# A change to a kernel

A Trainium2 kernel in raw Bass. Each change is traced through the code before it is run; then its result is given, and at the end why.

## The inputs

From the reference program:

~~~python
kernel_name = 'mk_early_fusion_d1_tok_img768_r4_755968'
~~~

The reference program's inputs, by name, type and shape:

~~~text
x: float32 [32, 64, 64, 3]
txt: float32 [32, 32, 192]
L0_tok_W: float32 [768, 192]
L0_tok_b: float32 [192]
L0_tok_pos_emb: float32 [16, 192]
L0_attn_Wq: float32 [192, 192]
L0_attn_bq: float32 [192]
L0_attn_Wk: float32 [192, 192]
L0_attn_bk: float32 [192]
L0_attn_Wv: float32 [192, 192]
L0_attn_bv: float32 [192]
L0_attn_Wo: float32 [192, 192]
L0_attn_bo: float32 [192]
L0_ffn_gate_w: float32 [8, 192]
L0_ffn_w13: float32 [8, 1024, 192]
L0_ffn_w2: float32 [8, 192, 512]
L0_ffn_norm_w: float32 [8, 192]
~~~

## The kernel

This version passes the check below. Parts that the changes do not touch are left out, as marked.

~~~python
from contextlib import ExitStack
import numpy as np
import concourse.bass as bass
from concourse import mybir
F32 = mybir.dt.float32
F32R = mybir.dt.float32r
BF16 = mybir.dt.bfloat16
U32 = mybir.dt.uint32
ALU = mybir.AluOpType
ACT = mybir.ActivationFunctionType
AX = mybir.AxisListType
P = 128
B, IMG, PATCH, CH = 32, 64, 16, 3
NPATCH = (IMG // PATCH) ** 2
PDIM = PATCH * PATCH * CH
PK = PDIM // P
NTXT = 32
S = NPATCH + NTXT
D = 192
D0, D1 = P, D - P
HEADS, HD = 12, 16
N = B * S
HALF = 64
GROUPS = 4
GT = 3
GP = 4
NT = GROUPS * GT
NPAIR = GROUPS * GP
GTOK = GT * P
E, H = 8, 512
MH = H // P
CAP = -(-5 * 2 * N // (4 * E))
CC, CR = 4, CAP // 4
ROW = D + E + 2
W_COL, ID_COL, RMS_COL = D, D + E, D + E + 1
SPP = E * CAP // P
FAR = 1.0e5
LN_EPS, RMS_EPS = 1e-5, 1e-6
assert CAP == 480 and N == 1536 and GTOK == 2 * S * GP
ORDER = [0, 2, 1, 3, 8, 10, 4, 6, 5, 7, 9, 11]
VCOLS = np.concatenate([np.arange(h * HD, (h + 1) * HD) for h in ORDER])
SCATTERED = {5: (0,), 6: (1,), 7: (2,), 9: (3,), 10: (4,), 11: (5,), 13: (6, 7), 14: (8,), 15: (9,), 16: (11,)}
BATCHES = [(0, 1, 2), (3, 4, 5), (6, 7, 8), (9,), (10,), (11,)]
EXP0, POW0 = 0, E
IDS0 = POW0 + 3
SPARE0 = IDS0 + NT
SMALL = SPARE0 + SPP
def shape_constants():
    c = {}
    half = D // 2
    inv = (1.0 / np.float32(10000.0) ** (np.arange(half, dtype=np.float32) * np.float32(2.0) / np.float32(D))).astype(np.float32)
    ang = (np.arange(S, dtype=np.float32)[:, None] * inv[None, :]).astype(np.float32)
    cos, sin = np.cos(ang), np.sin(ang)
    cos2 = np.repeat(cos, 2, axis=1)
    sin2 = np.stack([-sin, sin], axis=-1).reshape(S, D)
    rope = np.zeros((P, GT, 2, D), np.float32)
    for i in range(GT):
        at = (np.arange(P) + i * P) % S
        rope[:, i, 0] = cos2[at]
        rope[:, i, 1] = sin2[at]
    c["rope"] = rope.reshape(P, -1)
    mask = np.zeros((P, S), np.float32)
    for lo in (0, HALF):
        mask[lo:lo + S] = np.where(np.tril(np.ones((S, S), bool)), 0.0, -1.0e30)
    c["mask"] = mask
    experts = np.tile(np.arange(E, dtype=np.float32), (P, 1))
# ... lines 67 to 73 left out
def front(j):
    i, g = j % GP, j // GP
    first = GT * g
    xt = {0: first + 2, 2: first + 3, 3: first + 4}.get(i)
    qk = xt
    qkt = {0: first + 1, 1: first + 2, 3: first + 3}.get(i)
    keep = lambda t: t if t is not None and 0 <= t < NT else None
    return keep(xt), keep(qk), keep(qkt)
def projected(j):
    i, g = j % GP, j // GP
    t = {2: GT * g, 3: GT * g + 1, 0: GT * g - 1}.get(i)
    return t if t is not None and 0 <= t < NT else None
def last_tile(j):
    return GT * (j // GP) + min(j % GP, GT - 1)
def pairs_for(t):
    return GP * (t // GT) + t % GT + 2
def build(nc, patches, hinit, posb, tokb, tokw, wqkg, wv, wo, wot, gate, w13, w2, normw,
          rope, mask, small, order, ident, out):
    slots = nc.dram_tensor("slots", (E * CAP, ROW), F32, kind="Internal").ap()
    with ExitStack() as ctx:
        def sb(name, shape, dt=F32):
            return ctx.enter_context(nc.sbuf_tensor(name, shape, dt))
        def sem(name):
            return ctx.enter_context(nc.semaphore(name))
        idle_sb = sb("idle_sb", [P, 512], BF16)
        ident_sb = sb("ident_sb", [P, P])
        rope_sb = sb("rope_sb", [P, GT, 2, D])
        mask_sb = sb("mask_sb", [P, S])
# ... lines 102 to 113 left out
        wqkg0_sb = sb("wqkg0_sb", [P, 2 * D + E])
        wqkg1_sb = sb("wqkg1_sb", [D1 + 1, 2 * D + E])
        wv0_sb = sb("wv0_sb", [P, D])
        wv1_sb = sb("wv1_sb", [D1 + 1, D])
        wo0_sb = sb("wo0_sb", [P, D + E])
        wo1_sb = sb("wo1_sb", [D1 + 1, D + E])
        wot0_sb = sb("wot0_sb", [P, D + 1])
        wot1_sb = sb("wot1_sb", [D1, D + 1])
        gate_sb = sb("gate_sb", [P, 2, E])
        gatec_sb = sb("gatec_sb", [P, 2, E])
        early = sb("early", [P, PK * B * NPATCH])
        patch_sb = early[:, :].rearrange("p (k n) -> p k n", k=PK)
        rawa_sb = early[:, 0:2 * H]
        rawb_sb = early[:, 2 * H:4 * H]
        blank = sb("blank", [P, SPP * ROW])
        zero_sb = blank[:, :].rearrange("p (a r) -> p a r", r=ROW)
        hT = blank[:, 0:MH * CAP].rearrange("p (m c) -> p m c", m=MH)
        sg = blank[:, MH * CAP:(MH + 2) * CAP].rearrange("p (m c) -> p m c", m=2)
        o0 = (MH + 2) * CAP
        xw = blank[0:CR, o0:o0 + CC * D].rearrange("p (c d) -> p c d", c=CC)
        yw = blank[0:CR, o0 + CC * D:o0 + 2 * CC * D].rearrange("p (c d) -> p c d", c=CC)
        zn = blank[0:CR, o0 + 2 * CC * D:o0 + 2 * CC * D + CC * 2 * P].rearrange("p (c d) -> p c d", c=CC)
        keys = sb("keys", [P, max(4 * 2 * GTOK, E * CC * ROW)])
        kbd = keys[:, 0:4 * 2 * GTOK].rearrange("p (a b j k) -> p a b j k", a=2, b=2, j=2)
        zs = keys[0:CR, 0:E * CC * ROW].rearrange("p (e c r) -> p e c r", e=E, c=CC)
        h_all = sb("h_all", [P, NT, D])
        stats = sb("stats", [P, GT, 6])
        mv = sb("mv", [P, NT, 2])
        ve1 = sb("ve1", [P, NT])
        rstd1 = sb("rstd1", [P, NT])
        std1 = sb("std1", [P, NT])
        xn = sb("xn", [P, D])
        xT0 = sb("xT0", [P, 2, GTOK])
        xT1 = sb("xT1", [D1 + 1, 2, GTOK])
        rc = sb("rc", [P, 2 * D])
        rs = sb("rs", [P, 2 * D])
        qp = sb("qp", [P, 416])
        kk = sb("kk", [P, 2 * P])
        qT = sb("qT", [P, 2, 3, GTOK])
        vbd = sb("vbd", [P, 2, 2, HEADS // 2, 2, HD + 1])
        sm = sb("sm", [P, HEADS * S])
        mx = sb("mx", [P, HEADS])
        pr = sb("pr", [P, 2, HEADS, HALF])
        pT = sb("pT", [P, 2, HEADS // 2, P])
        rden = sb("rden", [P, HEADS])
        att = sb("att", [P, D])
        oT0 = sb("oT0", [P, 2, GTOK])
        oT1 = sb("oT1", [D1 + 1, 2, GTOK])
        st2 = sb("st2", [P, 6])
        mv2 = sb("mv2", [P, 2, 2])
        vp = sb("vp", [P, 2, 2])
        pw = sb("pw", [P, NT, 2])
        rows = sb("rows", [P, NT, ROW])
        gx = sb("gx", [P, NT, E])
        lg = sb("lg", [P, NT, E])
        top = sb("top", [P, NT, E])
        choice = sb("choice", [P, NT, E], U32)
        chosen = sb("chosen", [P, GT, 2])
        hot = sb("hot", [P, GT, 2, E])
        hots = sb("hots", [P, GT, E], BF16)
        count = sb("count", [P, E])
        pos = sb("pos", [P, GT, E])
        posk = sb("posk", [P, GT, 2, E])
        pk = sb("pk", [P, GT * 2])
        base = sb("base", [P, GT * 2])
        over = sb("over", [P, GT * 2])
        gapd = sb("gapd", [P, GT])
        ratio = sb("ratio", [P, GT])
        total = sb("total", [P, GT])
        wts = sb("wts", [P, GT, 2])
        wk = sb("wk", [P, GT, 2, E])
        slot = sb("slot", [P, NT * 2], U32)
        wah = sb("wah", [P, 2, 2 * H], F32R)
        wal = sb("wal", [P, 2, 2 * H], F32R)
        wbh = sb("wbh", [P, 2, 2 * H], F32R)
        wbl = sb("wbl", [P, 2, 2 * H], F32R)
        w2_sb = sb("w2_sb", [P, 2, MH, D])
# ... lines 191 to 196 left out
        sc = [ctx.enter_context(nc.psum_tensor(f"scores{i}", [P, 2, 512], F32)) for i in range(2)]
        b4 = ctx.enter_context(nc.psum_tensor("bank4", [P, 512], F32))
        b5 = ctx.enter_context(nc.psum_tensor("bank5", [P, 512], F32))
        b6 = ctx.enter_context(nc.psum_tensor("bank6", [P, 512], F32))
        b7 = ctx.enter_context(nc.psum_tensor("bank7", [P, 512], F32))
        up_bank = [sc[0][:, 0, :], sc[0][:, 1, :], sc[1][:, 0, :], sc[1][:, 1, :]]
        s_idle = sem("idle_operand_ready")
        s_patch = sem("patches_in"); s_patch_rest = sem("other_patches_in")
# ... lines 205 to 229 left out
        s_sc = sem("scores"); s_mx = sem("maximum_ready"); s_sh = sem("scores_shifted"); s_exp = sem("exp_ready")
        s_pt = sem("probs_turned"); s_pT = sem("pT_ready")
        s_pv = sem("values_product"); s_den = sem("denominator"); s_att = sem("attention_ready")
        s_ot = sem("attention_turned"); s_oT = sem("oT_ready"); s_proj = sem("projection")
        s_res = sem("residual_added"); s_lg = sem("logits_ready"); sC = sem("vector_step_C"); s_st2 = sem("statistics2"); s_diff = sem("logit_difference"); s_asg = sem("assign_step")
        s_vp2 = sem("variance2_ready"); s_pw = sem("rstd2_rms_ready"); s_row = sem("row_ready")
# ... lines 236 to 248 left out
        def parts(e, m):
            return (slice(0, CAP // 2), slice(CAP // 2, CAP)) if (e, m) == (E - 1, MH - 1) else (slice(0, CAP),)
        def place_patches(queue, batches):
            hg = h_all[:, :, :].rearrange("p (g t) d -> p g t d", t=GT)
            for b in batches:
                at = b * S
                queue.dma_start(hg[at % P:at % P + NPATCH, 1:GROUPS, at // P, :],
                                ptok_sb[b * NPATCH:(b + 1) * NPATCH, 1:GROUPS, :]).then_inc(s_ptok_in, 16)
        @block.sync
        def _(sp):
# ... lines 259 to 273 left out
            sp.dma_start(nw0_sb[:, :], normw[0:P, :]).then_inc(s_nw[0], 16)
            for n, lo in enumerate((0, D1)):
                sp.dma_start(nw1_sb[lo:lo + D1, :], normw[P:D, :]).then_inc(s_nw[1 + n], 16)
            sp.wait_ge(s_ptok, GROUPS)
            sp.wait_ge(s_h, 16)
# ... lines 279 to 282 left out
            def load_w13(e):
                at = s_raw[e % 2]
                sp.dma_start(rawa_sb, w13[e * D:e * D + P, :]).then_inc(at, 16)
                for lo in (0, D1):
                    sp.dma_start(rawb_sb[lo:lo + D1, :], w13[e * D + P:(e + 1) * D, :]).then_inc(at, 16)
            def load_w2(e):
                sp.dma_start(w2_sb[:, e % 2, :, :],
                             w2[e * H:(e + 1) * H, :].rearrange("(m p) d -> p m d", p=P)).then_inc(s_w2[e % 2], 16)
# ... lines 291 to 293 left out
            ho = out[0:N, :].rearrange("(t p) d -> p t d", p=P)
            def residual(lo, hi):
                sp.wait_ge(s_row, 2 * hi)
                sp.dma_start(ho[:, lo:hi, :], h_all[:, lo:hi, :]).then_inc(s_h_out, 16)
            def load_rows(e):
                sp.dma_start(zs[:, e, :, :],
                             slots[e * CAP:(e + 1) * CAP, :].rearrange("(c p) r -> p c r", p=CR)).then_inc(s_zs[e], 16)
# ... lines 301 to 317 left out
        def _(pe):
            def stay_warm(n, bank):
                for _ in range(n):
                    pe.matmul(bank[:, :], idle_sb[:, 0:P], idle_sb[:, :], start=True, stop=True)
            def patch_product(g, bank):
                for k in range(PK):
                    mm = pe.matmul(bank[:, 0:D], patch_sb[:, k, g * P:(g + 1) * P], tokw_sb[:, k, :],
                                   start=(k == 0), stop=(k == PK - 1))
                mm.then_inc(s_pe_tok, 1)
            def turn_x(t, bank):
                pe.wait_ge(s_xn, t + 1)
                pe.transpose(bank[:, 0:P], xn[:, 0:D0], ident_sb[:, :])
                pe.transpose(bank[0:D1, P:2 * P], xn[:, D0:D], ident_sb[:, :]).then_inc(s_xt, 1)
            def qk_product(t):
                pe.wait_ge(s_xT, t + 1)
                if t >= 1:
                    pe.wait_ge(s_qT, t)
                g, lo = (t // GT) % 2, (t % GT) * P
                pe.matmul(b4[:, 0:2 * D + E], xT0[:, g, lo:lo + P], wqkg0_sb[:, :], start=True, stop=False)
                pe.matmul(b4[:, 0:2 * D + E], xT1[:, g, lo:lo + P], wqkg1_sb[:, :], start=False, stop=True).then_inc(s_qkp, 1)
            def turn_qk(t):
                pe.wait_ge(s_k, t + 1)
                if t >= 1:
                    pe.wait_ge(s_kbd, 4 * t)
                for n in range(2):
                    mm = pe.transpose(b7[:, n * P:(n + 1) * P], kk[:, n * P:(n + 1) * P], ident_sb[:, :])
                mm.then_inc(s_kt, 1)
                pe.wait_ge(s_q, t + 1)
                for n in range(3):
                    mm = pe.transpose(b4[:, n * P:(n + 1) * P], qp[:, n * P:(n + 1) * P], ident_sb[:, :])
                mm.then_inc(s_qt, 1)
            def v_product(j):
                pe.wait_ge(s_xT, last_tile(j) + 1)
                if j >= 1:
                    pe.wait_ge(s_v, 4 * j)
                g, lo = (j // GP) % 2, (j % GP) * 2 * S
                for x, w, first in ((xT0, wv0_sb, True), (xT1, wv1_sb, False)):
                    for two in range(2):
                        mm = pe.matmul(b5[two * HALF:two * HALF + S, 0:D], x[:, g, lo + two * S:lo + (two + 1) * S],
                                       w[:, :], start=first, stop=not first)
                mm.then_inc(s_vp, 1)
            def scores(j):
                pe.wait_ge(s_qT, last_tile(j) + 1)
                pe.wait_ge(s_kbd, 4 * (last_tile(j) + 1))
                if j >= 2:
                    pe.wait_ge(s_pT, 2 * (j - 1))
                bank = sc[j % 2]
                g, at = (j // GP) % 2, (j % GP) * 2 * S
                causal = maskb_sb[:, :].unsqueeze(1)
                for r in range(2):
                    for lo in (0, HALF):
                        at64 = r * HALF
                        pe.matmul(bank[lo:lo + HALF, r, 0:6 * S], identb_sb[at64:at64 + HALF, at64:at64 + HALF],
                                  causal[at64:at64 + HALF].to_broadcast([HALF, 6, S]), start=True, stop=False)
                for n in range(3):
                    for two in range(2):
                        for r in range(2):
                            lo, at64, cols = two * HALF, r * HALF, slice(at + two * S, at + (two + 1) * S)
                            mm = pe.matmul(bank[lo:lo + S, r, 2 * n * S:2 * (n + 1) * S], qT[at64:at64 + HALF, g, n, cols],
                                           kbd[at64:at64 + HALF, g, n // 2, :, cols], start=False, stop=(n == 2))
                mm.then_inc(s_sc, 1)
            def turn_probs(j):
                pe.wait_ge(s_exp, j + 1)
                for p in range(HEADS // 2):
                    mm = pe.transpose(sc[j % 2][:, p // 3, (p % 3) * P:(p % 3 + 1) * P],
                                      pr[:, j % 2, 2 * p:2 * p + 2, :].rearrange("p a b -> p (a b)"), ident_sb[:, :])
                    if p % 3 == 2:
                        mm.then_inc(s_pt, 1)
            def values(j):
                pe.wait_ge(s_pT, 2 * (j + 1))
                pe.wait_ge(s_v, 4 * (j + 1))
                if j >= 1:
                    pe.wait_ge(s_oT, j)
                else:
                    pe.wait_ge(s_wogc, 2)
                t = projected(j)
                if t is not None:
                    pe.wait_ge(s_lg, t + 1)
                w = 2 * (HD + 1)
                for p in range(HEADS // 2):
                    for two in range(2):
                        lo = two * HALF
                        mm = pe.matmul(b6[lo:lo + HALF, p * w:(p + 1) * w], pT[:, j % 2, p, lo:lo + HALF],
                                       vbd[:, j % 2, two, p, :, :].rearrange("p a b -> p (a b)"), start=True, stop=True)
                mm.then_inc(s_pv, 1)
            def turn_attention(j):
                pe.wait_ge(s_att, j + 1)
                pe.transpose(b6[:, 0:P], att[:, 0:D0], ident_sb[:, :])
                pe.transpose(b6[0:D1, P:2 * P], att[:, D0:D], ident_sb[:, :]).then_inc(s_ot, 1)
            def project(t):
                pe.wait_ge(s_oT, pairs_for(t))
                g, lo = (t // GT) % 2, (t % GT) * P
                pe.matmul(b6[:, 0:D + E], oT0[:, g, lo:lo + P], wo0_sb[:, :], start=True, stop=False)
                pe.matmul(b6[:, 0:D + E], oT1[:, g, lo:lo + P], wo1_sb[:, :], start=False, stop=True).then_inc(s_proj, 1)
            def positions(b, bank):
                pe.wait_ge(s_hots, b + 1)
                if b == 0:
                    pe.wait_ge(s_before, 1)
                n = len(BATCHES[b])
                for i in range(n):
                    for q in range(i):
                        pe.matmul(bank[:, i * E:(i + 1) * E], every_sb[:, :], hots[:, q, :], start=(q == 0), stop=False)
                    pe.matmul(bank[:, i * E:(i + 1) * E], before_sb[:, :], hots[:, i, :], start=(i == 0), stop=True)
                for q in range(n):
                    mm = pe.matmul(bank[:, n * E:(n + 1) * E], every_sb[:, :], hots[:, q, :], start=(q == 0), stop=(q == n - 1))
                mm.then_inc(s_pos, 1)
            pe.wait_ge(s_idle, 1)
            stay_warm(10, b6)
            pe.wait_ge(s_patch, 16)
            pe.wait_ge(s_tokw, 16)
            patch_product(0, b7)
            pe.wait_ge(s_ptok, 1)
            pe.wait_ge(s_place, 1)
            for t in range(GT):
                pe.matmul(sc[t // 2][:, t % 2, 0:D], place_sb[:, t * P:(t + 1) * P], ptok_sb[:, 0, :],
                          start=True, stop=True).then_inc(s_placed, 1)
            stay_warm(5, b6)
            turn_x(0, b7)
            pe.wait_ge(s_wqkg[0], 16)
            pe.wait_ge(s_wqkg[1], 16)
            stay_warm(2, b6)
            pe.wait_ge(s_ready, 1)
            qk_product(0)
            turn_x(1, b5)
            pe.wait_ge(s_patch_rest, 16)
            patch_product(1, sc[1][:, 1, :])
            turn_qk(0)
            qk_product(1)
            def centre_gate():
                for n in range(2):
                    pe.wait_ge(s_gatew[n], 16)
                pe.matmul(sc[1][:, 0, 0:E], mean_sb[:, :], gate_sb[:, 0, :], start=True, stop=False)
                pe.matmul(sc[1][:, 0, 0:E], mean_sb[0:D1, :], gate_sb[0:D1, 1, :], start=False, stop=True).then_inc(s_gmean, 1)
            def gate_behind_output():
                for n in range(2):
                    pe.wait_ge(s_wot[n], 16)
                for n, (w, cols) in enumerate(((P, slice(0, P)), (D1 + 1, slice(P, D + 1)))):
                    o = b6[0:w, n * E:(n + 1) * E]
                    pe.matmul(o, wot0_sb[:, cols], gatec_sb[:, 0, :], start=True, stop=False)
                    mm = pe.matmul(o, wot1_sb[:, cols], gatec_sb[0:D1, 1, :], start=False, stop=True)
                mm.then_inc(s_wog, 1)
            pe.wait_ge(s_maskb, 1)
            for j in range(NPAIR + 1):
# ... lines 461 to 468 left out
                if j == 0:
                    patch_product(2, b6)
                if j == 1:
                    gate_behind_output()
# ... lines 473 to 504 left out
                if j == 0:
                    centre_gate()
                    patch_product(3, sc[1][:, 1, :])
                t = projected(j)
                if t is not None:
# ... lines 510 to 512 left out
            def turn(e):
                pe.wait_ge(s_zn, e + 1)
                if e >= 1:
                    pe.wait_ge(s_z, 2 * e)
                for n, bank in enumerate((b4, b5)):
                    for c in range(CC):
                        mm = pe.transpose(bank[:, c * CR:(c + 1) * CR], zn[:, c, n * P:(n + 1) * P],
                                          ident_sb[0:CR, 0:CR])
                    mm.then_inc(s_zt, 1)
            def expert(e):
                par = e % 2
                pe.wait_ge(s_wl, 2 * (e + 1))
                pe.wait_ge(s_zh, 2 * e + 1)
                for m in range(MH):
# ... lines 527 to 529 left out
                    for r in range(2):
# ... lines 531 to 539 left out
                        pe.matmul(o, wbh[:, par, cols], z1[:, par, :], start=False, stop=False)
                        mm = pe.matmul(o, wbl[:, par, cols], z1[:, par, :], start=False, stop=True)
                    mm.then_inc(s_up, 1)
                if e + 1 < E:
                    turn(e + 1)
                pe.wait_ge(s_w2[par], 16 * (e // 2 + 1))
                def down(c, parts, o):
                    for m in parts:
                        mm = pe.matmul(o, hT[:, m, c * CR:(c + 1) * CR], w2_sb[:, par, m, :],
                                       start=(m == 0), stop=(m == MH - 1))
                    return mm
                if e + 1 < E:
                    for c, parts in ((0, (0, 1, 2)), (2, (0, 1, 2)), (0, (3,)), (2, (3,)),
# ... lines 553 to 557 left out
                        if parts[0] == 0 and c % 2 == 0 and e >= 1:
                            pe.wait_ge(s_yw, CC * (e - 1) + c + 2)
                        mm = down(c, parts, (b6, b7)[c // 2][0:CR, (c % 2) * D:(c % 2 + 1) * D])
                        if c % 2 == 1:
                            mm.then_inc(s_down, 1)
                else:
                    banks = (b6, b7, b4, b5)
                    pe.wait_ge(s_yw, CC * e)
                    pe.wait_ge(s_z, 2 * E)
                    for c in range(CC):
                        pe.wait_ge(s_hT, MH * e + (3 if c < 2 else MH + 1))
                        for m in range(MH):
                            if c < 2 and m == MH - 1:
                                pe.wait_ge(s_hT, MH * (e + 1))
                            mm = pe.matmul(banks[c][0:CR, 0:D], hT[:, m, c * CR:(c + 1) * CR], w2_sb[:, par, m, :],
                                           start=(m == 0), stop=(m == MH - 1))
                        mm.then_inc(s_down, 1)
            stay_warm(28, up_bank[0])
            pe.wait_ge(s_disp, 32 * NT + 16)
# ... lines 577 to 581 left out
        def _(act):
            act.dma_start(tokw_sb[:, :, :], tokw).then_inc(s_tokw, 16)
            act.dma_start(ident_sb[:, :], ident).then_inc(s_ident, 16)
            act.dma_start(posb_sb[:, :], posb).then_inc(s_posb, 16)
            act.dma_start(tokb_sb[:, :], tokb).then_inc(s_tokb, 16)
# ... lines 587 to 589 left out
            act.dma_start(gate_sb[:, 0, :], gate[0:P, :]).then_inc(s_gatew[0], 16)
            act.dma_start(gate_sb[0:D1, 1, :], gate[P:D, :]).then_inc(s_gatew[1], 16)
            act.dma_start(orderf_sb[:, :], order).then_inc(s_order, 16)
            def copy_x(t, bank):
                g, lo = (t // GT) % 2, (t % GT) * P
                act.wait_ge(s_xt, t + 1)
                act.copy(xT0[:, g, lo:lo + P], bank[:, 0:P])
                act.copy(xT1[0:D1, g, lo:lo + P], bank[0:D1, P:2 * P]).then_inc(s_xT, 1)
            def copy_q(t):
                g, lo = (t // GT) % 2, (t % GT) * P
                act.wait_ge(s_qt, t + 1)
                act.copy(qT[:, g, :, lo:lo + P], b4[:, 0:3 * P].rearrange("p (n k) -> p n k", n=3)).then_inc(s_qT, 1)
            def copy_k(t):
                g, lo = (t // GT) % 2, (t % GT) * P
                act.wait_ge(s_kt, t + 1)
                for n in range(4):
                    act.copy(kbd[32 * n:32 * n + 32, g, :, n % 2, lo:lo + P],
                             b7[32 * n:32 * n + 32, 0:2 * P].rearrange("p (b k) -> p b k", b=2)).then_inc(s_kbd, 1)
            def copy_v(j):
                act.wait_ge(s_vp, j + 1)
                if j >= 2:
                    act.wait_ge(s_pv, j - 1)
                for two in range(2):
                    for odd in range(2):
                        row, lo = two * HALF, odd * HALF
                        act.copy(vbd[lo:lo + S, j % 2, two, :, odd, 0:HD],
                                 b5[row:row + S, 0:D].rearrange("p (a b d) -> p a b d", b=2, d=HD)[:, :, odd, :]).then_inc(s_v, 1)
            def exponent(j):
                act.wait_ge(s_sh, j + 1)
                if j >= 2:
                    act.wait_ge(s_pt, 2 * (j - 1))
                act.activation(pr[:, j % 2, :, 0:S], sm[:, :].rearrange("p (h k) -> p h k", k=S), ACT.Exp,
                               scale=HD ** -0.5).then_inc(s_exp, 1)
            def copy_probs(j):
                if j >= 2:
                    act.wait_ge(s_pv, j - 1)
                for r in range(2):
                    act.wait_ge(s_pt, 2 * j + r + 1)
                    act.copy(pT[:, j % 2, 3 * r:3 * r + 3, :].rearrange("p a b -> p (a b)"),
                             sc[j % 2][:, r, 0:3 * P]).then_inc(s_pT, 1)
            def copy_attention(j):
                g, lo = (j // GP) % 2, (j % GP) * 2 * S
                act.wait_ge(s_ot, j + 1)
                for o, rows_, at in ((oT0, P, 0), (oT1, D1, P)):
                    ins = act.copy(o[0:rows_, g, lo:lo + 2 * S].rearrange("p (a b) -> p a b", a=2),
                                   b6[0:rows_, at:at + P].rearrange("p (a b) -> p a b", a=2)[:, :, 0:S])
                ins.then_inc(s_oT, 1)
            def weight(b):
                n = len(BATCHES[b])
                act.wait_ge(s_gap, b + 1)
                act.activation(ratio[:, 0:n], gapd[:, 0:n], ACT.Exp).then_inc(s_ratio, 1)
            def split_high(e, n):
                par = e % 2
                if n == 0:
                    act.wait_ge(s_raw[par], 48 * (e // 2 + 1))
                if e >= 2 and n == 0:
                    act.wait_ge(s_up, MH * (e - 1))
                act.copy((wah, wbh)[n][:, par, :], (rawa_sb, rawb_sb)[n]).then_inc(s_wh, 1)
            act.wait_ge(s_ident, 16)
            act.copy(identb_sb[:, :], ident_sb[:, :])
            act.wait_ge(s_mask, 16)
            act.copy(maskb_sb[:, :], mask_sb[:, :]).then_inc(s_maskb, 1)
            copy_x(0, b7)
            copy_x(1, b5)
            act.wait_ge(s_kzero, 1)
            copy_q(0)
            copy_k(0)
            for j in range(NPAIR + 1):
                i = j % GP
                xt, qk, qkt = front(j)
                back = j >= 1
                if j == 1:
                    for n, w in enumerate((P, D1 + 1)):
                        act.wait_ge(s_wo[n], 16)
                        act.wait_ge(s_wog, 1)
                        act.copy((wo0_sb, wo1_sb)[n][:, D:D + E], b6[0:w, n * E:(n + 1) * E]).then_inc(s_wogc, 1)
                if back:
                    copy_probs(j - 1)
                if xt is not None:
# ... lines 669 to 695 left out
            def prepare(e):
                par = e % 2
                act.wait_ge(s_zt, 2 * e + 1)
                if e >= 2:
                    act.wait_ge(s_up, MH * (e - 1))
                act.mul(z0h[:, par, :], b4[:, 0:CAP], nw0_sb[:, e:e + 1]).then_inc(s_zh, 1)
                act.wait_ge(s_zt, 2 * e + 2)
                act.mul(z1[:, par, :], b5[:, 0:CAP], nw1_sb[:, e:e + 1]).then_inc(s_zh, 1)
            def weigh_x(e):
                act.wait_ge(s_zs[e], 16)
                if e >= 1:
                    act.wait_ge(s_yw, CC * e)
                for c in range(CC):
                    ins = act.mul(xw[:, c, :], zs[:, e, c, 0:D], zs[:, e, c, W_COL + e:W_COL + e + 1])
                ins.then_inc(s_xw, 1)
# ... lines 711 to 727 left out
        def _(dve):
            dve.memset(idle_sb[:, :], 0.0).then_inc(s_idle, 1)
            dve.memset(place_sb[:, :], 0.0).then_inc(s_pre, 1)
            dve.memset(xT1[D1:D1 + 1, :, :], 1.0)
            dve.memset(oT1[D1:D1 + 1, :, :], 1.0)
            dve.memset(qp[:, :], 0.0)
            dve.memset(vbd[:, :, :, :, :, :], 0.0).then_inc(s_pre, 1)
            dve.memset(count[:, :], 0.0)
            dve.memset(mean_sb[:, :], 1.0 / D)
            dve.memset(every_sb[:, :], 1.0)
            dve.memset(pr[:, :, :, :], 0.0).then_inc(s_ready, 1)
            dve.wait_ge(s_pre, 2)
            dve.memset(vbd[0:HALF, :, :, :, 0, HD:HD + 1], 1.0)
            dve.memset(vbd[HALF:P, :, :, :, 1, HD:HD + 1], 1.0)
            dve.wait_ge(s_ident, 16)
            dve.tensor_copy(place_sb[:, :].rearrange("p (b s) -> p b s", s=S)[:, :, 0:NPATCH],
                            ident_sb[:, :].rearrange("p (b s) -> p b s", s=NPATCH)).then_inc(s_place, 1)
            stat = [0]
            def statistics(tiles, n):
                lo, hi = tiles[0], tiles[-1] + 1
                for t in tiles:
                    ins = dve.bn_stats(stats[:, t - lo, :], h_all[:, t, :])
# ... lines 750 to 756 left out
                dve.wait_ge(s_stat, stat[0])
                dve.tensor_scalar(ve1[:, lo:hi], mv[:, lo:hi, 1], LN_EPS, None, ALU.add).then_inc(s_var1, 1)
            def deviation(tiles, n):
                lo, hi = tiles[0], tiles[-1] + 1
                dve.wait_ge(s_rstd1, n + 1)
                dve.tensor_tensor(std1[:, lo:hi], ve1[:, lo:hi], rstd1[:, lo:hi], ALU.mult).then_inc(s_std, 1)
            def norm1(t):
                if t >= 1:
                    dve.wait_ge(s_xt, t)
                dve.tensor_scalar(xn[:, :], h_all[:, t, :], mv[:, t:t + 1, 0], rstd1[:, t:t + 1],
                                  ALU.subtract, ALU.mult).then_inc(s_xn, 1)
            def rotate(t):
                i = t % GT
                dve.wait_ge(s_qkp, t + 1)
                if t < GT:
                    dve.wait_ge(s_rope[i], 16)
                if t >= 1:
                    dve.wait_ge(s_k, t)
                    dve.wait_ge(s_q, t)
                dve.wait_ge(s_std, (t + 1) if t < GT else GT + t // GT)
                dve.tensor_scalar(gx[:, t, :], b4[:, 2 * D:2 * D + E], std1[:, t:t + 1], None, ALU.mult)
                q2 = b4[:, 0:2 * D]
                cos = rope_sb[:, i, 0, :].unsqueeze(1).to_broadcast([P, 2, D])
                dve.tensor_tensor(rc[:, :].rearrange("p (a d) -> p a d", a=2), q2.rearrange("p (a d) -> p a d", a=2),
                                  cos, ALU.mult)
                pairs = q2.rearrange("p (a n two) -> p a n two", a=2, two=2)
                rs4 = rs[:, :].rearrange("p (a n two) -> p a n two", a=2, two=2)
                sin = rope_sb[:, i, 1, :].rearrange("p (n two) -> p n two", two=2)
                for k in range(2):
                    ins = dve.tensor_tensor(rs4[:, :, :, k], pairs[:, :, :, 1 - k],
                                            sin[:, :, k].unsqueeze(1).to_broadcast([P, 2, D // 2]), ALU.mult)
                ins.then_inc(s_rot, 1)
            def shift(j):
                dve.wait_ge(s_sc, j + 1)
                if j >= 1:
                    dve.wait_ge(s_exp, j)
                four = sc[j % 2][:, :, 0:6 * S].rearrange("p g (h k) -> p g h k", k=S)
                dve.tensor_reduce(mx[:, :].rearrange("p (g h) -> p g h", g=2), four, AX.X, ALU.max).then_inc(s_mx, 1)
                dve.wait_ge(s_mx, j + 1)
                dve.tensor_tensor(sm[:, :].rearrange("p (g h k) -> p g h k", g=2, k=S), four,
                                  mx[:, :].rearrange("p (g h) -> p g h", g=2).unsqueeze(3).to_broadcast([P, 2, 6, S]),
                                  ALU.subtract).then_inc(s_sh, 1)
            def divide(j):
                dve.wait_ge(s_pv, j + 1)
                o4 = b6[:, 0:HEADS * (HD + 1)].rearrange("p (h d) -> p h d", h=HEADS)
                dve.reciprocal(rden[:, :], o4[:, :, HD]).then_inc(s_den, 1)
                dve.wait_ge(s_den, j + 1)
                if j >= 1:
                    dve.wait_ge(s_ot, j)
                dve.tensor_tensor(att[:, :].rearrange("p (h d) -> p h d", h=HEADS), o4[:, :, 0:HD],
                                  rden[:, :].unsqueeze(2).to_broadcast([P, HEADS, HD]),
                                  ALU.mult).then_inc(s_att, 1)
            steps = [0]
            def link(ins):
                steps[0] += 1
                ins.then_inc(sC, 1)
                dve.wait_ge(sC, steps[0])
            def split_rest(e, n):
                par = e % 2
                dve.wait_ge(s_wh, 2 * e + n + 1)
                if n == 0:
                    dve.tensor_tensor(wal[:, par, :], rawa_sb, wah[:, par, :].bitcast(F32), ALU.subtract).then_inc(s_wl, 1)
                else:
                    dve.tensor_tensor(wbl[:, par, :], rawb_sb, wbh[:, par, :].bitcast(F32), ALU.subtract).then_inc(s_wl, 1)
            def residual(t):
                dve.wait_ge(s_proj, t + 1)
                ht = h_all[:, t, :]
                dve.tensor_tensor(ht, b6[:, 0:D], ht, ALU.add).then_inc(s_res, 1)
                dve.tensor_tensor(lg[:, t, :], b6[:, D:D + E], gx[:, t, :], ALU.add).then_inc(s_lg, 1)
                dve.wait_ge(s_res, t + 1)
                dve.bn_stats(st2[:, :], ht).then_inc(s_st2, 1)
                dve.wait_ge(s_lg, t + 1)
                dve.max(top[:, t, :], lg[:, t, :]).then_inc(s_top, 1)
                dve.wait_ge(s_st2, 2 * t + 1)
                dve.bn_aggr(mv2[:, t % 2, :], st2[:, :]).then_inc(s_st2, 1)
                dve.wait_ge(s_top, t + 1)
                dve.max_index(choice[:, t, :], top[:, t, :], lg[:, t, :]).then_inc(s_choice, 1)
                dve.wait_ge(s_st2, 2 * t + 2)
                v = mv2[:, t % 2, 1:2]
                if t >= 2:
                    dve.wait_ge(s_pw, t - 1)
                dve.tensor_scalar(vp[:, t % 2, 0:1], v, LN_EPS, None, ALU.add)
                dve.tensor_scalar(vp[:, t % 2, 1:2], v, 1.0 + RMS_EPS / 4, LN_EPS * RMS_EPS / 4,
                                  ALU.mult, ALU.add).then_inc(s_vp2, 1)
            def norm2(t):
                dve.wait_ge(s_pw, t + 1)
                dve.tensor_scalar(rows[:, t, 0:D], h_all[:, t, :], mv2[:, t % 2, 0:1], pw[:, t, 0:1],
                                  ALU.subtract, ALU.mult).then_inc(s_row, 1)
                dve.scalar_tensor_tensor(rows[:, t, RMS_COL:RMS_COL + 1], pw[:, t, 1:2], vp[:, t % 2, 0:1], pw[:, t, 0:1],
                                         ALU.mult, ALU.mult).then_inc(s_row, 1)
            def pick(b):
                tiles = BATCHES[b]
                n, lo, hi = len(tiles), tiles[0], tiles[-1] + 1
                if b >= 1:
                    dve.wait_ge(s_slot, b)
                dve.wait_ge(s_choice, hi)
                link(dve.tensor_copy(chosen[:, 0:n, :], choice[:, lo:hi, 0:2]))
                ex = small_sb[:, EXP0:EXP0 + E].unsqueeze(1).to_broadcast([P, 2 * n, E])
                link(dve.tensor_tensor(hot[:, 0:n, :, :].rearrange("p a b e -> p (a b) e"), ex,
                                       chosen[:, 0:n, :].rearrange("p a b -> p (a b)").unsqueeze(2).to_broadcast([P, 2 * n, E]),
                                       ALU.is_equal))
                dve.tensor_tensor(hots[:, 0:n, :], hot[:, 0:n, 0, :], hot[:, 0:n, 1, :], ALU.add).then_inc(s_hots, 1)
                dve.tensor_tensor(gapd[:, 0:n], top[:, lo:hi, 1], top[:, lo:hi, 0], ALU.subtract).then_inc(s_diff, 1)
            def scale_gap(b):
                tiles = BATCHES[b]
                n, lo, hi = len(tiles), tiles[0], tiles[-1] + 1
                dve.wait_ge(s_diff, b + 1)
                dve.wait_ge(s_pw, hi)
                dve.tensor_tensor(gapd[:, 0:n], gapd[:, 0:n], pw[:, lo:hi, 0], ALU.mult).then_inc(s_gap, 1)
            def route(b):
                pick(b)
                scale_gap(b)
            def assign(b, bank):
                tiles = BATCHES[b]
                n, lo, hi = len(tiles), tiles[0], tiles[-1] + 1
                dve.wait_ge(s_pos, b + 1)
                dve.tensor_tensor(pos[:, 0:n, :], bank[:, 0:n * E].rearrange("p (a e) -> p a e", e=E),
                                  count[:, :].unsqueeze(1).to_broadcast([P, n, E]), ALU.add).then_inc(s_asg, 1)
                dve.wait_ge(s_ratio, b + 1)
                dve.tensor_scalar(total[:, 0:n], ratio[:, 0:n], 1.0, None, ALU.add).then_inc(s_asg, 1)
                at = 8 * b
                dve.wait_ge(s_asg, at + 1)
                dve.tensor_tensor(posk[:, 0:n, :, :], hot[:, 0:n, :, :],
                                  pos[:, 0:n, :].unsqueeze(2).to_broadcast([P, n, 2, E]), ALU.mult).then_inc(s_asg, 1)
                dve.wait_ge(s_asg, at + 2)
                dve.reciprocal(wts[:, 0:n, 0], total[:, 0:n]).then_inc(s_asg, 1)
                dve.wait_ge(s_asg, at + 3)
                dve.tensor_reduce(pk[:, 0:2 * n], posk[:, 0:n, :, :].rearrange("p a b e -> p (a b) e"), AX.X,
                                  ALU.add).then_inc(s_asg, 1)
                dve.wait_ge(s_asg, at + 4)
                dve.tensor_tensor(wts[:, 0:n, 1], wts[:, 0:n, 0], ratio[:, 0:n], ALU.mult).then_inc(s_asg, 1)
                dve.wait_ge(s_asg, at + 5)
                dve.scalar_tensor_tensor(base[:, 0:2 * n], chosen[:, 0:n, :].rearrange("p a b -> p (a b)"), float(CAP),
                                         pk[:, 0:2 * n], ALU.mult, ALU.add)
                dve.tensor_scalar(over[:, 0:2 * n], pk[:, 0:2 * n], float(CAP), FAR, ALU.is_ge, ALU.mult).then_inc(s_asg, 1)
                dve.wait_ge(s_asg, at + 6)
                dve.tensor_tensor(wk[:, 0:n, :, :], hot[:, 0:n, :, :],
                                  wts[:, 0:n, :].unsqueeze(3).to_broadcast([P, n, 2, E]), ALU.mult).then_inc(s_asg, 1)
                dve.wait_ge(s_asg, at + 7)
                dve.tensor_tensor(slot[:, 2 * lo:2 * hi], over[:, 0:2 * n], base[:, 0:2 * n], ALU.add)
                dve.wait_ge(s_asg, at + 8)
                dve.tensor_tensor(rows[:, lo:hi, W_COL:W_COL + E], wk[:, 0:n, 0, :], wk[:, 0:n, 1, :],
                                  ALU.add).then_inc(s_slot, 1)
                dve.tensor_tensor(count[:, :], bank[:, n * E:(n + 1) * E], count[:, :], ALU.add).then_inc(s_posr, 1)
            def route_last(t, b, bank):
                pick(b)
                scale_gap(b)
                norm2(t)
                assign(b, bank)
# ... lines 906 to 909 left out
            def patch_tokens(g, bank):
                dve.wait_ge(s_pe_tok, g + 1)
                dve.tensor_tensor(ptok_sb[:, g, :], bank[:, 0:D], posb_sb[:, :], ALU.add).then_inc(s_ptok, 1)
            patch_tokens(0, b7)
            dve.wait_ge(s_h0, 16)
            for t in range(GT):
                dve.wait_ge(s_placed, t + 1)
                dve.tensor_tensor(h_all[:, t, :], sc[t // 2][:, t % 2, 0:D], h_all[:, t, :], ALU.add).then_inc(s_hin, 1)
                dve.wait_ge(s_hin, t + 1)
                statistics((t,), t)
# ... lines 920 to 925 left out
            rotate(0)
            patch_tokens(1, sc[1][:, 1, :])
            norm1(2)
            rotate(1)
            for j in range(NPAIR + 1):
# ... lines 931 to 934 left out
                if j == 0:
                    patch_tokens(2, b6)
                t = projected(j - 1)
                if t is not None:
# ... lines 939 to 962 left out
                if j == 0:
                    dve.wait_ge(s_gmean, 1)
                    for n in range(2):
                        w = (P, D1)[n]
                        dve.tensor_tensor(gatec_sb[0:w, n, :], gate_sb[0:w, n, :], sc[1][0:w, 0, 0:E], ALU.subtract).then_inc(s_gatec, 1)
                    patch_tokens(3, sc[1][:, 1, :])
                t = projected(j)
                if t is not None:
# ... lines 971 to 975 left out
            def scale(e):
                dve.wait_ge(s_zs[e], 16)
                if e >= 1:
                    dve.wait_ge(s_zt, 2 * e)
                dve.tensor_copy(tok[:, e, :], zs[:, e, :, ID_COL]).then_inc(s_tok, 1)
                rms = zs[:, e, :, RMS_COL:RMS_COL + 1]
                dve.tensor_tensor(zn[:, :, 0:D], zs[:, e, :, 0:D], rms.to_broadcast([CR, CC, D]), ALU.mult)
                dve.tensor_tensor(zn[:, :, D:2 * P], zs[:, e, :, D0:D], rms.to_broadcast([CR, CC, D1]),
                                  ALU.mult).then_inc(s_zn, 1)
            def z_rest(e):
                par = e % 2
                dve.wait_ge(s_zh, 2 * e + 1)
                dve.scalar_tensor_tensor(z0l[:, par, :], b4[:, 0:CAP], nw0_sb[:, e:e + 1],
                                         z0h[:, par, :].bitcast(F32), ALU.mult, ALU.subtract).then_inc(s_z, 1)
                dve.wait_ge(s_zh, 2 * e + 2)
                low = z1[D1:P, par, :]
                dve.scalar_tensor_tensor(low, b5[D1:P, 0:CAP], nw1_sb[D1:P, e:e + 1],
                                         low.bitcast(F32), ALU.mult, ALU.subtract).then_inc(s_z, 1)
            def weigh(e, c, o):
                dve.scalar_tensor_tensor(yw[:, c, :], o, zs[:, e, c, W_COL + e:W_COL + e + 1], xw[:, c, :],
                                         ALU.mult, ALU.add).then_inc(s_yw, 1)
# ... lines 997 to 1025 left out
        def _(pool):
            pool.memset(keys[:, 0:4 * 2 * GTOK], 0.0).then_inc(s_kzero, 1)
            def rstd(tiles, n):
                lo, hi = tiles[0], tiles[-1] + 1
                pool.wait_ge(s_var1, n + 1)
                pool.tensor_tensor(rstd1[:, lo:hi], ve1[:, lo:hi], small_sb[:, POW0:POW0 + hi - lo],
                                   ALU.pow).then_inc(s_rstd1, 1)
            def rotated(t):
# ... lines 1034 to 1036 left out
                pool.tensor_tensor(kk[:, 0:D], rc[:, D:2 * D], rs[:, D:2 * D], ALU.add)
                pool.tensor_tensor(kk[:, D:2 * P], rc[:, D + D0:2 * D], rs[:, D + D0:2 * D], ALU.add).then_inc(s_k, 1)
                if t >= 1:
                    pool.wait_ge(s_qt, t)
                def four(x):
                    return x[:, 0:P].rearrange("p (j par d) -> p par j d", par=2, d=HD)
                def two(x):
                    return x[:, P:D].rearrange("p (j par d) -> p par j d", par=2, d=HD)
                pool.tensor_tensor(qp[:, 0:288].rearrange("p (par x) -> p par x", x=144)[:, :, 0:P].rearrange(
                    "p par (j x) -> p par j x", x=32)[:, :, :, 0:HD], four(rc), four(rs), ALU.add)
                pool.tensor_tensor(qp[:, 256:416].rearrange("p (par x) -> p par x", x=80)[:, :, 0:64].rearrange(
                    "p par (j x) -> p par j x", x=32)[:, :, :, 0:HD], two(rc), two(rs), ALU.add).then_inc(s_q, 1)
            def power2(t):
                pool.wait_ge(s_vp2, t + 1)
                pool.tensor_tensor(pw[:, t, :], vp[:, t % 2, :], small_sb[:, POW0:POW0 + 2],
                                   ALU.pow).then_inc(s_pw, 1)
            def scatter(t):
                pool.wait_ge(s_slot, [t in tiles for tiles in BATCHES].index(True) + 1)
                pool.wait_ge(s_row, 2 * (t + 1))
                for k in range(2):
                    pool.indirect_dma_start(
                        out=slots, out_offset=bass.IndirectOffsetOnAxis(ap=slot[:, 2 * t + k:2 * t + k + 1], axis=0),
                        in_=rows[:, t, :], in_offset=None,
                        bounds_check=E * CAP - 1, oob_is_err=False).then_inc(s_disp, 16)
# ... lines 1061 to 1103 left out
_INS = ["patches", "hinit", "posb", "tokb", "tokw", "wqkg", "wv", "wo", "wot", "gate", "w13", "w2", "normw",
        "rope", "mask", "small", "order", "ident"]
def kernel(x, txt, L0_tok_W, L0_tok_b, L0_tok_pos_emb, L0_attn_Wq, L0_attn_bq, L0_attn_Wk, L0_attn_bk,
# ... lines 1107 to 1115 left out
    arrays = {
        "patches": flat.transpose(1, 0, 2),
        "hinit": hinit.reshape(NT, P, D).transpose(1, 0, 2),
        "posb": np.tile(a["L0_tok_pos_emb"], (P // NPATCH, 1)),
        "tokb": np.tile(a["L0_tok_b"][None, :], (P, 1)),
# ... lines 1121 to 1135 left out
    for name in _INS:
        arr = np.ascontiguousarray(arrays[name])
        feeds[f"in_{name}"] = arr
        args.append(nc.dram_tensor(f"in_{name}", arr.shape, mybir.dt.from_np(arr.dtype), kind="ExternalInput").ap())
    args.append(nc.dram_tensor("out_rows", (N + CAP, D), F32, kind="ExternalOutput").ap())
# ... lines 1141 to 1144 left out
~~~

## The check

Each version is built for the chip and then run in the instruction-level simulator with its race detector on. The run must end, and the outputs must be finite and agree with the reference within bounds. A version can fail by a data race, a semaphore race, a deadlock, NaN or inf, wrong values, a read of memory that it has not written, or a refusal by the build. The simulator fills memory that was never written with NaN and refuses most reads of bytes that still belong to an earlier tile.

## Change 1, to the kernel above

~~~diff
--- before.py
+++ after.py
@@ -21,6 +21,7 @@
 HEADS, HD = 12, 16
 N = B * S
 HALF = 64
+WIDE = HALF + S
 GROUPS = 4
 GT = 3
 GP = 4
@@ -154,7 +155,7 @@
         sm = sb("sm", [P, HEADS * S])
         mx = sb("mx", [P, HEADS])
         pr = sb("pr", [P, 2, HEADS, HALF])
-        pT = sb("pT", [P, 2, HEADS // 2, P])
+        pT = sb("pT", [P, 2, HEADS // 2, WIDE])
         rden = sb("rden", [P, HEADS])
         att = sb("att", [P, D])
         oT0 = sb("oT0", [P, 2, GTOK])
@@ -379,8 +380,9 @@
             def turn_probs(j):
                 pe.wait_ge(s_exp, j + 1)
                 for p in range(HEADS // 2):
-                    mm = pe.transpose(sc[j % 2][:, p // 3, (p % 3) * P:(p % 3 + 1) * P],
-                                      pr[:, j % 2, 2 * p:2 * p + 2, :].rearrange("p a b -> p (a b)"), ident_sb[:, :])
+                    mm = pe.transpose(sc[j % 2][:, p // 3, (p % 3) * WIDE:(p % 3 + 1) * WIDE],
+                                      pr[0:WIDE, j % 2, 2 * p:2 * p + 2, :].rearrange("p a b -> p (a b)"),
+                                      ident_sb[0:WIDE, 0:WIDE])
                     if p % 3 == 2:
                         mm.then_inc(s_pt, 1)
             def values(j):
@@ -397,13 +399,14 @@
                 for p in range(HEADS // 2):
                     for two in range(2):
                         lo = two * HALF
-                        mm = pe.matmul(b6[lo:lo + HALF, p * w:(p + 1) * w], pT[:, j % 2, p, lo:lo + HALF],
+                        hi = min(lo + HALF, WIDE)
+                        mm = pe.matmul(b6[lo:hi, p * w:(p + 1) * w], pT[:, j % 2, p, lo:hi],
                                        vbd[:, j % 2, two, p, :, :].rearrange("p a b -> p (a b)"), start=True, stop=True)
                 mm.then_inc(s_pv, 1)
             def turn_attention(j):
                 pe.wait_ge(s_att, j + 1)
-                pe.transpose(b6[:, 0:P], att[:, 0:D0], ident_sb[:, :])
-                pe.transpose(b6[0:D1, P:2 * P], att[:, D0:D], ident_sb[:, :]).then_inc(s_ot, 1)
+                pe.transpose(b6[:, 0:WIDE], att[0:WIDE, 0:D0], ident_sb[0:WIDE, 0:WIDE])
+                pe.transpose(b6[0:D1, P:P + WIDE], att[0:WIDE, D0:D], ident_sb[0:WIDE, 0:WIDE]).then_inc(s_ot, 1)
             def project(t):
                 pe.wait_ge(s_oT, pairs_for(t))
                 g, lo = (t // GT) % 2, (t % GT) * P
@@ -626,13 +629,13 @@
                 for r in range(2):
                     act.wait_ge(s_pt, 2 * j + r + 1)
                     act.copy(pT[:, j % 2, 3 * r:3 * r + 3, :].rearrange("p a b -> p (a b)"),
-                             sc[j % 2][:, r, 0:3 * P]).then_inc(s_pT, 1)
+                             sc[j % 2][:, r, 0:3 * WIDE]).then_inc(s_pT, 1)
             def copy_attention(j):
                 g, lo = (j // GP) % 2, (j % GP) * 2 * S
                 act.wait_ge(s_ot, j + 1)
                 for o, rows_, at in ((oT0, P, 0), (oT1, D1, P)):
                     ins = act.copy(o[0:rows_, g, lo:lo + 2 * S].rearrange("p (a b) -> p a b", a=2),
-                                   b6[0:rows_, at:at + P].rearrange("p (a b) -> p a b", a=2)[:, :, 0:S])
+                                   b6[0:rows_, at:at + 2 * HALF].rearrange("p (a b) -> p a b", a=2)[:, :, 0:S])
                 ins.then_inc(s_oT, 1)
             def weight(b):
                 n = len(BATCHES[b])
@@ -798,13 +801,13 @@
                                   ALU.subtract).then_inc(s_sh, 1)
             def divide(j):
                 dve.wait_ge(s_pv, j + 1)
-                o4 = b6[:, 0:HEADS * (HD + 1)].rearrange("p (h d) -> p h d", h=HEADS)
-                dve.reciprocal(rden[:, :], o4[:, :, HD]).then_inc(s_den, 1)
+                o4 = b6[0:WIDE, 0:HEADS * (HD + 1)].rearrange("p (h d) -> p h d", h=HEADS)
+                dve.reciprocal(rden[0:WIDE, :], o4[:, :, HD]).then_inc(s_den, 1)
                 dve.wait_ge(s_den, j + 1)
                 if j >= 1:
                     dve.wait_ge(s_ot, j)
-                dve.tensor_tensor(att[:, :].rearrange("p (h d) -> p h d", h=HEADS), o4[:, :, 0:HD],
-                                  rden[:, :].unsqueeze(2).to_broadcast([P, HEADS, HD]),
+                dve.tensor_tensor(att[0:WIDE, :].rearrange("p (h d) -> p h d", h=HEADS), o4[:, :, 0:HD],
+                                  rden[0:WIDE, :].unsqueeze(2).to_broadcast([WIDE, HEADS, HD]),
                                   ALU.mult).then_inc(s_att, 1)
             steps = [0]
             def link(ins):
~~~

### Trace

**Step 1. The hunks in order.**
- Constants: `WIDE = HALF + S`, a new module name.
- Allocation: the last dimension of `pT` goes from `P` to `WIDE`.
- `turn_probs`: the output columns in `sc[j % 2]` become `WIDE` per pair, the input becomes `pr[0:WIDE, ...]`, and the identity is cut to `WIDE` square.
- `values`: a new `hi`; it sets the `b6` rows and the `pT` columns.
- `turn_attention`: outputs in `b6` are `WIDE` columns, inputs are `att[0:WIDE, ...]`, identity cut.
- `copy_probs`: reads `sc[j % 2][:, r, 0:3 * WIDE]`.
- `copy_attention`: `at + P` becomes `at + 2 * HALF`.
- `divide`: `b6`, `rden` and `att` are cut to `0:WIDE` rows.
- No semaphore or wait line is altered.

**Step 2. The constants.** NPATCH = (64 // 16)² = 16, so S = 16 + 32 = 48 and WIDE = 64 + 48 = 112. `S` and `HALF` both stand above the new line. A pair of samples occupies rows 0 to 47 and 64 to 111; 112 is one past the last useful row. `pT` shrinks from 2·6·128 to 2·6·112 elements per partition, so space is not in question.

**Step 3. Shapes in `turn_probs`.** For p = 0 the input `pr[0:112, 0, 0:2, :]` flattens to [112, 128]. The identity is [112, 112], so input.T @ identity is [128, 112], and the output slice is columns 0:112 of bank half 0.
- p = 2 writes columns 224:336 of half 0 and increments `s_pt`.
- p = 3 writes columns 0:112 of half 1.
- p = 5 writes columns 224:336 of half 1 and increments again.

The largest end is 336 of 512 fp32, inside one bank. Input, identity and output are all F32. Contraction over 112 partitions begins at partition 0, and `identb_sb` is not involved. Two increments per j remain, which `pe.wait_ge(s_pT, 2 * (j + 1))` and `act.wait_ge(s_pt, 2 * j + r + 1)` rely on.

**Step 4. Are rows 0 to 111 of `pr` written and finite?** `dve.memset(pr[:, :, :, :], 0.0)` covers the pad columns 48 to 63, and the exponent writes columns 0:S on every partition. Rows 48 to 63 come from the mask matmul, which writes `bank[lo:lo + HALF, r, 0:6 * S]`. The mask there is zero from `np.zeros((P, S))`, with only `lo:lo + S` replaced. Those scores are 0, the maximum is 0, and the exponent is 1: finite. The transpose spreads no NaN.

**Step 5. `copy_probs` against `pT`.** The destination `pT[:, j % 2, 3r:3r+3, :]` flattens to [128, 336]; the source is columns 0:336 of bank half r, [128, 336]. All 128 output partitions were written, because the transposed free size is 2·64 = 128. Pair p inside `pT` starts at p·112 and in the bank at (p % 3)·112, so the packings match. Does a stale score column leak in? Scores occupy columns 0:288, all of which the three transposes overwrite before the increment the copy waits for. No leak.

**Step 6. `values`.** w = 34.
- For two = 0: lo = 0, hi = min(64, 112) = 64; stationary `pT[:, j % 2, p, 0:64]`, output `b6[0:64]`.
- For two = 1: lo = 64, hi = min(128, 112) = 112; stationary columns 64:112, M = 48, output `b6[64:112]`.

The last pair writes columns 170:204. The stationary columns and output rows agree in both cases. An output of 48 rows starting at 64 sits at a legal column position (0/32/64/96). Each product has `start=True, stop=True` and nothing accumulates across pairs. The Trainium skill's page on PSUM says such a start clears bits over the bank in the written quadrants, not the data, so the columns of earlier pairs survive.

Moving operand `vbd` has 128 rows of (odd, key): `pT` partition is a·64 + key, as before, and rows 48:64 and 112:128 of `pT` hold the pad zeros of `pr`. The zeroed `vbd` there is also finite.

**Step 7. `divide`: does it read a `b6` row that `values` no longer writes?** Rows 112 to 127 are now unwritten by `values`. The read is `b6[0:WIDE, 0:HEADS * (HD + 1)]`, that is rows 0:112 and columns 0:204, exactly the union of [0:64] and [64:112] with 6·34 = 204 columns. `rden[0:WIDE, :]` is written whole before its read, behind `dve.wait_ge(s_den, j + 1)`. The broadcast goes from [112, 12, 1] to [112, 12, 16], matching `o4[:, :, 0:HD]` and `att[0:WIDE, :]`. Rows 48 to 63 divide by a sum of 48 ones: `vbd` has 1.0 in column HD for the matching half and `pT` holds the value 1 for 48 keys, so the denominator is 48, not zero. There is one PSUM tensor input per instruction.

**Step 8. `turn_attention`.** `att[0:112, 0:128]` with identity [112, 112] gives [128, 112] into `b6[:, 0:112]`. `att[0:112, 128:192]` gives [64, 112] into `b6[0:64, 128:240]`. Rows 112:128 of `att` are never written now; is anything still reading them? These two transposes are its printed readers, and both stop at 112.

Columns 112:128 of `b6` keep old data. `copy_attention` takes at : at + 128, splits it as 2×64 and keeps 0:48 of each: columns 0:48 and 64:112 past `at`. Those are inside the 112 written, on 128 rows for `oT0` and 64 for `oT1`. 2·HALF equals P, so the edit there alters nothing.

**Step 9. Order on `b6` after the narrowing.** `turn_attention` writes rows 112:128, which `values` no longer touches first. Could it overtake the DVE reading those rows from an earlier `project`? `values(j)` carries `pe.wait_ge(s_lg, t + 1)` for the projected tile, and `turn_attention` further waits on `s_att`, incremented by DVE after `divide`. The residual reads precede it through that wait on PE's queue. `project` waits `pe.wait_ge(s_oT, pairs_for(t))`, so it follows the copies, and its `start=True` product rewrites all 128 rows of columns 0:200 before `residual` reads `b6[:, 0:D]` and `b6[:, D:D + E]`. The untouched columns and rows reach no output.

**Step 10. Trips.** At j = 0, `pT` parity 0 is first written by the copy and then read behind `s_pT` 2. At j = 7, parity 1, the copy waits `s_pv` 6, releasing j = 5's read of the same half. At j = 15 the waits are `s_pt` 31 and 32, which sixteen pairs at two increments supply. Part of the main loop body is left out; the functions' counts are unchanged, so no verdict is drawn from it.

**Step 11. Weighing.** In every cut access the reader stays inside the rows or columns that the writer covers. The riskiest new access is DVE's read of `b6` after the second half shrank to 48 rows; `o4 = b6[0:WIDE, ...]` closes it, together with the transposes on `att[0:WIDE, ...]`. No race, stale row or illegal operand was found, and the forecast is a pass.

Verdict before the run: it passes the check (chance of passing: 95 in 100).

### Result

The version passed the check. It also gave the right result on a Trainium2 chip.

## Why change 1 passed

A near version produced NaN or inf:

~~~text
NonfiniteError: rden has 512 nonfinite elements, 2.083333333333333%
~~~

From that version to this one:

~~~diff
--- before.py
+++ after.py
@@ -400,5 +400,6 @@
                     for two in range(2):
                         lo = two * HALF
-                        mm = pe.matmul(b6[lo:lo + S, p * w:(p + 1) * w], pT[:, j % 2, p, lo:lo + S],
+                        hi = min(lo + HALF, WIDE)
+                        mm = pe.matmul(b6[lo:hi, p * w:(p + 1) * w], pT[:, j % 2, p, lo:hi],
                                        vbd[:, j % 2, two, p, :, :].rearrange("p a b -> p (a b)"), start=True, stop=True)
                 mm.then_inc(s_pv, 1)
@@ -801,11 +802,11 @@
             def divide(j):
                 dve.wait_ge(s_pv, j + 1)
-                o4 = b6[:, 0:HEADS * (HD + 1)].rearrange("p (h d) -> p h d", h=HEADS)
-                dve.reciprocal(rden[:, :], o4[:, :, HD]).then_inc(s_den, 1)
+                o4 = b6[0:WIDE, 0:HEADS * (HD + 1)].rearrange("p (h d) -> p h d", h=HEADS)
+                dve.reciprocal(rden[0:WIDE, :], o4[:, :, HD]).then_inc(s_den, 1)
                 dve.wait_ge(s_den, j + 1)
                 if j >= 1:
                     dve.wait_ge(s_ot, j)
-                dve.tensor_tensor(att[:, :].rearrange("p (h d) -> p h d", h=HEADS), o4[:, :, 0:HD],
-                                  rden[:, :].unsqueeze(2).to_broadcast([P, HEADS, HD]),
+                dve.tensor_tensor(att[0:WIDE, :].rearrange("p (h d) -> p h d", h=HEADS), o4[:, :, 0:HD],
+                                  rden[0:WIDE, :].unsqueeze(2).to_broadcast([WIDE, HEADS, HD]),
                                   ALU.mult).then_inc(s_att, 1)
             steps = [0]
~~~

The easiest place to break is `divide`: every `b6` row that it inverts must come from this pair's `values`. The version writes `b6[lo:hi, ...]` with `hi = min(lo + HALF, WIDE)`, so rows 0:64 and 64:112, and reads `b6[0:WIDE, 0:HEADS * (HD + 1)]`, the same 112 rows and columns 0:204. The kernel before the change wrote `lo:lo + HALF`, all 128 rows.

The near version wrote `lo:lo + S`, rows 0:48 and 64:112, while `divide` still read all of `b6`. Rows 48:64 and 112:128, 32 rows, kept old data.

The count fits the first `divide` (likely; the message gives no step). `stay_warm` on `b6` multiplies `idle_sb`, memset to 0.0, over 512 columns; `patch_product(2, b6)` then covers only columns 0:192. Denominators stand in column 17h + 16: head 10 in 186, head 11 in 203. Only column 203 holds zero, and its reciprocal is infinite. Read as `[P, HEADS, HD]`, `rden` has 128·12·16 = 24576 elements; 32 rows times 16 gives 512, which is 2.0833%.

The wider first slice (`two` = 0, rows 0:64) supplies rows 48:64, where the denominator is 48; the cut in `divide` drops 112:128. The deciding rule, that a row of a reused PSUM bank that a reciprocal reads must be written in the same round, comes from the code.

The trace in hindsight. Step 7 decided it: it asked whether `divide` reads a row that `values` no longer writes, matched 0:112 with the union of 0:64 and 64:112, and found 48 as the denominator of rows 48 to 63. The near version's 512 elements are those rows and 112:128 failing.

Step 6 is false in "The zeroed `vbd` there": the memset of `vbd[0:HALF, :, :, :, 0, HD:HD + 1]` to 1.0, and its twin for `HALF:P`, also cover rows 48:64 and 112:128, so column HD of the matching half holds 1.0 there. The zeros of `pT` still cancel it.

Step 10 left the main loop's unprinted lines undecided; the pass settles that for the simulator, and the chip run gave the right result.

To carry over. When a product into a reused PSUM bank is narrowed to fewer rows, compare its written rows with the rows of every later reader, a reciprocal above all: an unwritten row keeps whatever the bank's previous user left, here a zero.
